# GNN, skip LSTM and graph-attention layers over 64 batches

A Trainium2 kernel in raw Bass, and a series of changes to it. Each change is traced through the code, then its result is given.

The kernel runs a graph convolution, a multi-skip LSTM and several residual graph layers over 64 batches, handled mostly in 16 groups of four. Each phase is one or more blocks in which the engines that it needs, among tensor, scalar, vector, gpsimd and sync, run their own slot or step sequences, so that one slot holds stages of several groups. Values are split into a high and a low float32r half, written in several phases by `take_hi` on the scalar engine and `take_lo` on the vector engine, and `mm3` combines the halves in three products. Buffers with a parity index alternate between two halves, and PSUM banks are shared between stages by index. Counting semaphores, waited on with values derived from the slot or step number, together with the order within each engine's queue, order producers, readers and rewrites.

## The inputs

The reference program's inputs, by name, type and shape:

~~~text
x: float32 [64, 128, 128]
adj: float32 [128, 128]
L0_gnn_Wg0: float32 [128, 128]
L0_gnn_bg0: float32 [128]
L0_gnn_Wg1: float32 [128, 128]
L0_gnn_bg1: float32 [128]
L0_gnn_Wih: float32 [4, 512, 128]
L0_gnn_Whh: float32 [4, 512, 128]
L0_gnn_bih: float32 [4, 512]
L0_gnn_bhh: float32 [4, 512]
L1_gnn_W1: float32 [256, 128]
L1_gnn_b1: float32 [256]
L1_gnn_g1: float32 [256]
L1_gnn_be1: float32 [256]
L1_gnn_W2: float32 [128, 256]
L1_gnn_b2: float32 [128]
L1_gnn_g2: float32 [128]
L1_gnn_be2: float32 [128]
L2_gnn_W_lin: float32 [128, 128]
L2_gnn_W_val: float32 [128, 128]
L2_gnn_a: float32 [4, 32]
L2_gnn_W_out: float32 [128, 128]
L2_gnn_src: int32 [256]
L2_gnn_dst: int32 [256]
L3_gnn_W1: float32 [128, 256]
L3_gnn_W2: float32 [256, 512]
L3_gnn_W3: float32 [512, 128]
~~~

## The kernel

This version passes the check below. Parts that the changes do not touch are left out, as marked.

~~~python
from contextlib import ExitStack
import concourse.bass as bass
from concourse import mybir
F32 = mybir.dt.float32
F32R = mybir.dt.float32r
I32 = mybir.dt.int32
ALU = mybir.AluOpType
ACT = mybir.ActivationFunctionType
B, T, D = 64, 128, 128
GB = 4
GN = GB * T
NG = B // GB
SKIPS = 4
E = 256
ET = E // 128
HEADS = 4
HD = D // HEADS
SLOPE = 0.2
EPS_NORM = 1e-5
EPS_LOG = 1e-8
NEG = -3.0e38
HI, LO = 0, 1
GNN = dict(Wg0=(0, 128), adjT=(128, 256), Wg1=(256, 384))
GNN_COLS = 384
LSTM_COLS = SKIPS * 2 * 4 * D
WHOLE = dict(L1W1=(0, 256), L1W2=(256, 512), WOUT=(512, 640), L3W3=(640, 1152))
WHOLE_COLS = 1152
LATE = dict(QV=(0, 256), L3W1=(256, 512), L3W2=(512, 1536))
LATE_COLS = 1536
V_BIH, V_BHH, V_B1, V_G1, V_BE1, V_B2, V_G2, V_BE2, V_A = 0, 16, 32, 34, 36, 38, 39, 40, 41
VEC_COLS = 42
def f32(ap):
    return ap.bitcast(F32)
# ... lines 34 to 44 left out
def slots(eng, depth, body, unroll=2):
    lead = (depth + 3) // 2 * 2
    for i in range(lead):
        body(i, i % 2)
    if lead % unroll:
        lead = unroll
    with eng.Fori(lead // unroll, NG // unroll) as turn:
        for k in range(unroll):
            body(unroll * turn + k, k % 2)
    for i in range(NG, NG + depth):
        body(i, i % 2)
def live(i, behind):
    return not isinstance(i, int) or 0 <= i - behind < NG
def wait(eng, sem, value):
    if not isinstance(value, int) or value > 0:
        eng.wait_ge(sem, value)
def group4(ap):
    return [ap[:, b * 128:(b + 1) * 128] for b in range(GB)]
def mm3(nc, out, wh, wl, xh, xl, start, stop):
    nc.tensor.matmul(out, wh, xh, start=start, stop=False)
    nc.tensor.matmul(out, wh, xl, start=False, stop=False)
    return nc.tensor.matmul(out, wl, xh, start=False, stop=stop)
# ... lines 67 to 70 left out
def take_hi(nc, out, psum, func=ACT.Copy):
    return nc.scalar.activation(out, psum, func)
def take_lo(nc, out, psum, hi, relu=False):
    if relu:
        return nc.vector.scalar_tensor_tensor(out=out, in0=psum, scalar=0.0, in1=f32(hi), op0=ALU.max, op1=ALU.subtract)
    return nc.vector.tensor_tensor(out, psum, f32(hi), ALU.subtract)
class Mem:
    pass
def build(nc, x, xt, adj, gnn_w, lstm_w, whole_w, late_w, vecs, bg0, bg1, src, dst, out):
    with ExitStack() as ctx:
        m = Mem()
        def sb(name, shape, dt=F32):
            return ctx.enter_context(nc.sbuf_tensor(name, shape, dt))
# ... lines 84 to 104 left out
        m.ps = ctx.enter_context(nc.psum_tensor("ps", [128, 8, 512], F32))
        with ExitStack() as hctx:
            m.lstm = hctx.enter_context(nc.sbuf_tensor("lstm", [128, 2, LSTM_COLS], F32R))
            m.H = hctx.enter_context(nc.sbuf_tensor("H", [128, 2, B, T], F32R))
            with ExitStack() as actx:
                m.lraw = actx.enter_context(nc.sbuf_tensor("lraw", [128, LSTM_COLS], F32))
                m.w_landed = actx.enter_context(nc.semaphore("w_landed"))
                m.bg0 = actx.enter_context(nc.sbuf_tensor("bg0b", [128, 128], F32))
                m.biasrow = actx.enter_context(nc.sbuf_tensor("biasrow", [128, 128], F32R))
                m.rowsum4 = actx.enter_context(nc.sbuf_tensor("rowsum4", [128, GN], F32R))
                m.xt = actx.enter_context(nc.sbuf_tensor("xt", [128, 2, GN], F32))
# ... lines 116 to 119 left out
        with nc.sbuf_tensor("pre1", [128, 2, B, T], F32) as m.pre1, nc.sbuf_tensor("pre2", [128, B, T], F32) as m.pre2:
# ... lines 121 to 123 left out
def setup(nc, m, xt, adj, gnn_w, lstm_w, vecs, bg0, bg1, src, dst):
    with ExitStack() as ctx:
        def sb(name, shape, dt=F32):
            return ctx.enter_context(nc.sbuf_tensor(name, shape, dt))
        def sem(name):
            return ctx.enter_context(nc.semaphore(name))
# ... lines 130 to 161 left out
        with nc.Block() as block:
            @block.sync
            def _(sp):
                sp.dma_start(m.gnn[:, :], gnn_w).then_inc(loaded, 16)
                sp.dma_start(adjn[:, :], adj).then_inc(loaded, 16)
                sp.dma_start(m.vec[:, :], vecs).then_inc(loaded, 16)
                sp.dma_start(m.bg0[:, :], bg0.partition_broadcast(128)).then_inc(loaded, 16)
                sp.dma_start(bg1b[:, :], bg1.partition_broadcast(128)).then_inc(loaded, 16)
                for k, ids in enumerate((src, dst)):
                    sp.dma_start(row_i[:, k, :], ids.partition_broadcast(128)).then_inc(loaded, 16)
                    sp.dma_start(col_i[:, k, :], ids.rearrange("(n a) -> n a", a=ET)).then_inc(loaded, 16)
                for g in range(2):
                    sp.dma_start(m.xt[:, g, :], xt[:, g * GN:(g + 1) * GN]).then_inc(x_landed, 16)
                sp.dma_start(m.lraw[:, :], lstm_w).then_inc(m.w_landed, 16)
                sp.wait_ge(x_landed, 32)
# ... lines 177 to 275 left out
            def _(act):
                act.wait_ge(dv, 16)
                nc.scalar.activation(dinv[:, 1:2], dinv[:, 0:1], ACT.Sqrt).then_inc(ac, 1)
                act.wait_ge(pe, 4)
                nc.scalar.activation(m.loga[:, :], ps[:, 5, 0:E], ACT.Ln, bias=eps_log[:, 0:1]).then_inc(ac, 1)
            @block.tensor
            def _(t_):
# ... lines 283 to 305 left out
                nc.tensor.matmul(ps[:, 4, 0:128], ones[:, :], m.gnn[:, GNN["adjT"][0]:GNN["adjT"][1]], start=True,
                                 stop=True).then_inc(pe, 1)
def l0_gnn(nc, m, xt, late_w):
    with ExitStack() as ctx:
        def sb(name, shape, dt=F32):
            return ctx.enter_context(nc.sbuf_tensor(name, shape, dt))
        def sem(name):
            return ctx.enter_context(nc.semaphore(name))
# ... lines 314 to 320 left out
        H = m.H[:, :, :, :].rearrange("p k (g b) t -> p k g (b t)", b=GB)
# ... lines 322 to 328 left out
        DEPTH = 3
        with nc.Block() as block:
            @block.sync
            def _(sp):
                sp.dma_start(late_raw[:, :, :].rearrange("p g c -> p (g c)"), late_w).then_inc(m.w_landed, 16)
                def slot(i, parity):
                    if not isinstance(i, int) or 2 <= i < NG:
                        sp.wait_ge(prod[0], i - 1)
                        sp.dma_start(m.xt[:, parity, :], xtd[:, i, :]).then_inc(landed[parity], 16)
                slots(sp, DEPTH, slot)
                for u in range(2):
                    sp.wait_ge(landed[u], 16 * (NG // 2 - 1))
            @block.tensor
            def _(pe):
                def slot(i, parity):
                    if live(i, 3):
                        pe.wait_ge(ah_lo, i - 2)
                        wait(pe, H_lo, i - 3)
                        nc.tensor.matmul(ps[:, 3, :], m.biasrow[:, :], m.rowsum4[:, :], start=True, stop=False)
                        mm3(nc, ps[:, 3, :], m.wg1[:, HI, :], m.wg1[:, LO, :], ah[:, HI, :], ah[:, LO, :], False,
                            True).then_inc(prod[3], 1)
                    if live(i, 2):
                        pe.wait_ge(h_ready, i - 1)
                        mm_each(nc, ps[:, 2, :], h, adj_t).then_inc(prod[2], 1)
                    if live(i, 1):
                        pe.wait_ge(xw_ready, i)
                        nc.tensor.matmul(ps[:, 1, :], adj_t, xw[:, :], start=True, stop=True).then_inc(prod[1], 1)
                    if live(i, 0):
                        wait(pe, landed[parity], 8 * (i - parity))
                        mm_each(nc, ps[:, 0, :], m.xt[:, parity, :], w0).then_inc(prod[0], 1)
                slots(pe, DEPTH, slot)
            @block.scalar
            def _(act):
                def slot(i, parity):
                    if live(i, 3):
                        act.wait_ge(prod[3], i - 2)
                        take_hi(nc, H[:, HI, i - 3, :], ps[:, 3, :], ACT.Relu).then_inc(H_hi, 1)
                    if live(i, 2):
                        act.wait_ge(prod[2], i - 1)
                        take_hi(nc, ah[:, HI, :], ps[:, 2, :]).then_inc(ah_hi, 1)
                    if live(i, 1):
                        act.wait_ge(prod[1], i)
                        nc.scalar.activation(h[:, :], ps[:, 1, :], ACT.Relu).then_inc(h_ready, 1)
                slots(act, DEPTH, slot)
            @block.vector
            def _(v):
                def slot(i, parity):
                    if live(i, 3):
                        v.wait_ge(H_hi, i - 2)
                        take_lo(nc, H[:, LO, i - 3, :], ps[:, 3, :], H[:, HI, i - 3, :], relu=True).then_inc(H_lo, 1)
                    if live(i, 2):
                        v.wait_ge(ah_hi, i - 1)
                        take_lo(nc, ah[:, LO, :], ps[:, 2, :], ah[:, HI, :]).then_inc(ah_lo, 1)
                    if live(i, 3):
                        if isinstance(i, int) and i == 3:
# ... lines 384 to 386 left out
                    if live(i, 0):
                        wait(v, prod[1], i)
                        v.wait_ge(prod[0], i + 1)
                        nc.vector.tensor_tensor(xw[:, :].rearrange("p (b d) -> p b d", b=GB),
# ... lines 391 to 395 left out
            def _(pool):
                def slot(i, parity):
                    if live(i, 3):
                        hold(pool, w_hi, i - 2, passed)
                        for w, raw in ((lstm, lraw), (later, late_raw)):
                            last = nc.gpsimd.tensor_tensor(w[:, LO, i - 3, :], raw[:, i - 3, :],
                                                           f32(w[:, HI, i - 3, :]), ALU.subtract)
                        last.then_inc(w_lo, 1)
                slots(pool, DEPTH, slot)
def l0_lstm(nc, m, x, whole_w):
    with ExitStack() as ctx:
        def sb(name, shape, dt=F32):
            return ctx.enter_context(nc.sbuf_tensor(name, shape, dt))
# ... lines 409 to 415 left out
        x_landed = ctx.enter_context(nc.semaphore("b_x"))
        ps = m.ps
        gate_prod, gate_act, cell_done, tanh_done, h_raw, h_hi, h_done, H_done, own, passed = [
            ctx.enter_context(nc.semaphore(f"b_{n}")) for n in ("gate_prod", "gate_act", "cell", "tanh", "h_raw", "h_hi", "h", "H", "own", "passed")]
        class Loop:
            def __init__(self, p, before):
                self.p, self.nw = p, T // p
                self.nb = {1: 4, 2: 8, 3: 8, 4: 16}[p]
# ... lines 424 to 439 left out
            def cols(self, ap):
                return ap.rearrange("a (b w) -> a b w", w=self.nw)
            def step(self, i, k):
                return self.steps * i + (self.step0 + k)
            def gate(self, i, k):
                return self.per * i + (self.gate0 + self.ahead[k])
            def own(self, i, k):
                return self.own_at[-1] * i + (self.own0 + self.own_at[k + 1])
            def last(self, i, k):
                if k:
                    return self, i, k - 1
                if isinstance(i, int) and i == 0:
                    return self.before and (self.before, self.before.turns - 1, self.before.steps - 1)
                return self, i - 1, self.steps - 1
# ... lines 454 to 463 left out
        with nc.Block() as block:
            @block.sync
            def _(sp):
                sp.dma_start(m.whole[:, :], whole_w).then_inc(x_landed, 16)
                for k in range(4):
                    c = slice(k * B // 4, (k + 1) * B // 4)
                    sp.dma_start(m.X[:, c, :], x[c].rearrange("b n d -> n b d")).then_inc(x_landed, 16)
                sp.wait_ge(x_landed, 16 * 5)
            @block.gpsimd
            def _(pool):
                def cut(L, i, k):
                    s, q = L.order[k]
                    if s == L.p - 1:
                        hi_, lo_ = [L.H[:, j, i, q, :, :, s] for j in (HI, LO)]
                        hold(pool, h_hi, L.step(i, k) + 1, passed)
                        nc.gpsimd.tensor_tensor(lo_, L.cols(hf[:, q, 0:L.n]), f32(hi_), ALU.subtract).then_inc(H_done, 1)
                all_steps(pool, cut)
            @block.tensor
            def _(pe):
                def step(L, i, k):
                    s, q = L.order[k]
                    first = isinstance(i, int) and k < 2
                    if L.before and first:
                        P = L.before
                        pe.wait_ge(H_done, P.end0 + (q + 1) * L.nb // P.nb)
                    if L.before or not first:
                        M, j, k1 = L.last(i, k)
                        pe.wait_ge(gate_act, M.gate(j, k1))
                    W = m.lstm[:, :, :].rearrange("a k (p w g c) -> a k p w g c", p=SKIPS, w=2, g=4)
                    xh, xl = [L.H[:, j, i, q, :, :, s] for j in (HI, LO)]
                    for g in L.gates[k]:
                        out_ = L.cols(ps[:, 4 * q + g, 0:L.n])
                        last = mm3(nc, out_, W[:, HI, L.p - 1, 0, g, :], W[:, LO, L.p - 1, 0, g, :], xh, xl, True, s == 0)
                        if s == 0:
                            last.then_inc(gate_prod, 1)
                    if s:
                        if L.before and isinstance(i, int) and k == 2:
                            pe.wait_ge(H_done, L.end0)
                        pe.wait_ge(h_done, L.kept * i + (L.kept0 + k - 1))
                        for g in L.gates[k]:
                            mm3(nc, ps[:, 4 * q + g, 0:L.n], W[:, HI, L.p - 1, 1, g, :], W[:, LO, L.p - 1, 1, g, :],
                                hs[:, q, HI, 0:L.n], hs[:, q, LO, 0:L.n], False, True).then_inc(gate_prod, 1)
                all_steps(pe, step)
            @block.scalar
            def _(act):
                def tanh_cell(L, i, k):
                    q = L.order[k][1]
                    act.wait_ge(cell_done, L.step(i, k) + 1)
                    nc.scalar.activation(tanc[:, q, 0:L.n], cell[:, q, 0:L.n], ACT.Tanh).then_inc(tanh_done, 1)
                def step(L, i, k):
                    q = L.order[k][1]
                    for j, g in enumerate(L.gates[k]):
                        if j == 2 and k and L.last(i, k):
                            tanh_cell(*L.last(i, k))
                        if g == 3 and (L.before or not (isinstance(i, int) and k < 2)):
                            act.wait_ge(h_raw, L.step(i, k - 1))
                        act.wait_ge(gate_prod, L.gate(i, k) + j + 1)
                        col = 4 * (L.p - 1) + g
                        nc.scalar.activation(gates[:, q, g, 0:L.n], ps[:, 4 * q + g, 0:L.n],
                                             ACT.Tanh if g == 2 else ACT.Sigmoid,
                                             bias=m.lbias[:, col:col + 1]).then_inc(gate_act, 1)
                    if k == 0 and L.last(i, k):
                        tanh_cell(*L.last(i, k))
                all_steps(act, step)
                L = loops[-1]
                tanh_cell(L, L.turns - 1, L.steps - 1)
            @block.vector
            def _(v):
                def state(L, i, k):
                    s, q = L.order[k]
                    v.wait_ge(tanh_done, L.step(i, k) + 1)
                    if k < 2:
                        wait(v, H_done, L.ends * i + (L.end0 + k - 1))
                    nc.vector.tensor_tensor(hf[:, q, 0:L.n], gates[:, q, 3, 0:L.n], tanc[:, q, 0:L.n],
                                            ALU.mult).then_inc(h_raw, 1)
                    if s == L.p - 1:
                        hi_, lo_ = [L.H[:, j, i, q, :, :, s] for j in (HI, LO)]
                        new = L.cols(hf[:, q, 0:L.n])
                    else:
                        hi_, lo_ = [hs[:, q, j, 0:L.n] for j in (HI, LO)]
                        new = hf[:, q, 0:L.n]
                    v.wait_ge(h_raw, L.step(i, k) + 1)
                    nc.vector.tensor_copy(hi_, new).then_inc(h_hi, 1)
                    if s < L.p - 1:
                        v.wait_ge(h_hi, L.step(i, k) + 1)
                        nc.vector.tensor_tensor(lo_, new, f32(hi_), ALU.subtract).then_inc(h_done, 1)
                def step(L, i, k):
                    s, q = L.order[k]
                    i_, f_, g_ = [gates[:, q, g, 0:L.n] for g in range(3)]
                    c_ = cell[:, q, 0:L.n]
                    v.wait_ge(gate_act, L.gate(i, k) + 2)
                    if s == 0:
                        nc.vector.tensor_tensor(c_, i_, g_, ALU.mult).then_inc(cell_done, 1)
                    else:
                        nc.vector.tensor_tensor(ig[:, q, 0:L.n], i_, g_, ALU.mult).then_inc(own, 1)
                    if L.last(i, k):
                        state(*L.last(i, k))
                    if s:
                        v.wait_ge(gate_act, L.gate(i, k) + 3)
                        nc.vector.tensor_tensor(fc[:, q, 0:L.n], f_, c_, ALU.mult).then_inc(own, 1)
                        v.wait_ge(own, L.own(i, k))
                        nc.vector.tensor_tensor(c_, ig[:, q, 0:L.n], fc[:, q, 0:L.n], ALU.add).then_inc(cell_done, 1)
                all_steps(v, step)
                L = loops[-1]
                state(L, L.turns - 1, L.steps - 1)
def finish_norm(nc, v, m, stats, ctx, tag, rec):
    chain = Chain(v, ctx.enter_context(nc.semaphore(f"{tag}_gather")))
    S = stats[:, :, :]
    t = ctx.enter_context(nc.sbuf_tensor(f"{tag}_t", [128, 2, B], F32))
# ... lines 573 to 590 left out
def add_and_count(nc, v, X, ps, stats, g, added, counted):
    nc.vector.tensor_tensor(X[:, g, :], ps, X[:, g, :], ALU.add).then_inc(added, 1)
    v.wait_ge(added, g + 1)
    S = stats[:, :, :].rearrange("p (g b) s -> p g b s", b=GB)
# ... lines 595 to 597 left out
def l0_residual(nc, m):
    with ExitStack() as ctx:
        hsum = ctx.enter_context(nc.sbuf_tensor("hsum", [128, 2, GN], F32))
        stats = ctx.enter_context(nc.sbuf_tensor("r_stats", [128, B, 6], F32))
        summed, turned, added, counted, rec, root, passed = [
            ctx.enter_context(nc.semaphore(f"r_{n}")) for n in ("sum", "turn", "add", "count", "rec", "root", "passed")]
        H = m.H[:, :, :, :].rearrange("p k (g b) t -> p k g (b t)", b=GB)
        X = m.X[:, :, :].rearrange("p (g b) d -> p g (b d)", b=GB)
        ps = m.ps
        DEPTH = 2
        with nc.Block() as block:
            @block.gpsimd
            def _(pool):
                def slot(i, parity):
                    if live(i, 0):
                        hold(pool, turned, i - 1, passed)
                        nc.gpsimd.tensor_tensor(hsum[:, parity, :], f32(H[:, HI, i, :]), f32(H[:, LO, i, :]),
                                                ALU.add).then_inc(summed, 1)
                slots(pool, DEPTH, slot, 4)
            @block.tensor
            def _(pe):
                def slot(i, parity):
                    if live(i, 1):
                        u = (parity + 1) % 2
                        wait(pe, added, i - 2)
                        pe.wait_ge(summed, i)
                        for o, h in zip(group4(ps[:, u, :]), group4(hsum[:, u, :])):
                            last = nc.tensor.transpose(o, h, m.ident[:, :])
                        last.then_inc(turned, 1)
                slots(pe, DEPTH, slot, 4)
            @block.vector
            def _(v):
                def slot(i, parity):
                    if live(i, 2):
                        v.wait_ge(turned, i - 1)
                        add_and_count(nc, v, X, ps[:, parity, :], stats, i - 2, added, counted)
                slots(v, DEPTH, slot, 4)
                v.wait_ge(counted, NG)
                finish_norm(nc, v, m, stats, ctx, "r", rec)
            @block.scalar
            def _(act):
                root_norm(nc, act, m, rec, root)
def late(m, name, k, a=0, b=None):
    c0, c1 = LATE[name]
    return m.late[:, k, c0 + a:(c1 if b is None else c0 + b)]
# ... lines 643 to 652 left out
def l1(nc, m):
    with ExitStack() as ctx:
        def sb(name, shape, dt=F32):
            return ctx.enter_context(nc.sbuf_tensor(name, shape, dt))
        def sem(name):
            return ctx.enter_context(nc.semaphore(name))
# ... lines 659 to 665 left out
        X = m.X[:, :, :].rearrange("p (g b) d -> p g (b d)", b=GB)
# ... lines 667 to 672 left out
        with nc.Block() as block:
            @block.vector
            def _(v):
                def slot(i, parity):
                    if live(i, 0):
                        wait(v, agged, i - 1)
                        wait(v, stored, i - 1)
                        norm_group(nc, m, xs[:, parity, :], X[:, i, :], i).then_inc(normed, 1)
                    if live(i, 2):
                        for t in range(2):
# ... lines 683 to 692 left out
            def _(act):
                def slot(i, parity):
                    if live(i, 1):
                        wait(act, wide, 2 * (i - 2))
                        act.wait_ge(agged, i)
                        nc.scalar.activation(agg[:, (parity + 1) % 2, :], ps[:, 0, :], ACT.Copy).then_inc(copied, 1)
                    if live(i, 2):
                        for t in range(2):
# ... lines 701 to 703 left out
                    if live(i, 0):
                        act.wait_ge(normed, i + 1)
                        nc.scalar.activation(X[:, i, :], xs[:, parity, :], ACT.Copy).then_inc(stored, 1)
                slots(act, 2, slot)
                for t in range(2):
# ... lines 709 to 711 left out
            def _(pe):
                def slot(i, parity):
                    if live(i, 1):
                        pe.wait_ge(normed, i)
                        wait(pe, copied, i - 1)
                        mm_each(nc, ps[:, 0, :], xs[:, (parity + 1) % 2, :], m.ahat[:, :]).then_inc(agged, 1)
                    if live(i, 2):
                        g = i - 2
                        pe.wait_ge(copied, g + 1)
                        wait(pe, kept, 2 * (g - 1))
                        for t in range(2):
                            nc.tensor.matmul(ps[:, 2 * parity + 2 + t, :], whole(m, "L1W1", t), agg[:, parity, :],
                                             start=True, stop=True).then_inc(wide, 1)
                slots(pe, 2, slot)
        hid = sb("c_hid", [128, 2, 2, GN])
        relu, prod, kept2, counted2, rec2, root2, chs2 = [sem(f"c2_{n}") for n in (
            "relu", "prod", "kept", "counted", "rec", "root", "chain")]
        with nc.Block() as block:
            @block.scalar
            def _(act):
                def slot(i, parity):
                    if live(i, 0):
                        wait(act, prod, i - 1)
                        for t in range(2):
                            nc.scalar.activation(hid[:, parity, t, :], pre1[:, t, i, :], ACT.Relu, bias=coef[:, 1, t:t + 1],
                                                 scale=coef[:, 0, t:t + 1]).then_inc(relu, 1)
                slots(act, 1, slot, 4)
                act.wait_ge(rec2, 1)
                nc.scalar.activation(tmp[:, 2, 4:5], tmp[:, 2, 3:4], ACT.Sqrt).then_inc(root2, 1)
            @block.vector
            def _(v):
                def slot(i, parity):
                    if live(i, 1):
                        v.wait_ge(prod, i)
                        nc.vector.tensor_scalar(pre2[:, i - 1, :], ps[:, (parity + 1) % 2, :], m.vec[:, V_B2:V_B2 + 1],
                                                None, ALU.add).then_inc(kept2, 1)
                        v.wait_ge(kept2, i)
                        nc.vector.bn_stats(st2[:, i - 1, :], pre2[:, i - 1, :]).then_inc(counted2, 1)
                slots(v, 1, slot, 4)
                v.wait_ge(counted2, NG)
                batch_coef(nc, v, 1, Chain(v, chs2), st2[:, :, :].rearrange("p g s -> p (g s)"),
                           m.vec[:, V_G2:V_G2 + 1], m.vec[:, V_BE2:V_BE2 + 1], coef[:, 0, 2:3], coef[:, 1, 2:3],
                           tmp[:, 2, :], rec2, root2)
            @block.tensor
            def _(pe):
                def slot(i, parity):
                    if live(i, 1):
                        q = (parity + 1) % 2
                        pe.wait_ge(relu, 2 * i)
                        wait(pe, kept2, i - 2)
                        for t in range(2):
                            last = nc.tensor.matmul(ps[:, q, :], whole(m, "L1W2", t), hid[:, q, t, :], start=t == 0,
                                                    stop=t == 1)
                        last.then_inc(prod, 1)
                slots(pe, 1, slot, 4)
# ... lines 767 to 769 left out
        with nc.Block() as block:
            @block.scalar
            def _(act):
                def slot(i, parity):
                    if live(i, 0):
                        wait(act, turned, i - 1)
                        nc.scalar.activation(z[:, parity, :], pre2[:, i, :], ACT.Identity, bias=coef[:, 1, 2:3],
                                             scale=coef[:, 0, 2:3]).then_inc(scaled, 1)
                slots(act, 1, slot, 4)
                root_norm(nc, act, m, rec3, root3)
            @block.tensor
            def _(pe):
                def slot(i, parity):
                    if live(i, 0):
                        wait(pe, added, i - 1)
                        pe.wait_ge(scaled, i + 1)
                        for o, c in zip(group4(ps[:, parity, :]), group4(z[:, parity, :])):
                            last = nc.tensor.transpose(o, c, m.ident[:, :])
                        last.then_inc(turned, 1)
                slots(pe, 1, slot, 4)
            @block.vector
            def _(v):
                def slot(i, parity):
                    if live(i, 1):
                        v.wait_ge(turned, i)
                        add_and_count(nc, v, X, ps[:, (parity + 1) % 2, :], stats, i - 1, added, counted3)
                slots(v, 1, slot, 4)
                v.wait_ge(counted3, NG)
                finish_norm(nc, v, m, stats, ctx, "c", rec3)
def l2(nc, m):
    with ExitStack() as ctx:
        def sb(name, shape, dt=F32, c=ctx):
            return c.enter_context(nc.sbuf_tensor(name, shape, dt))
        def sem(name):
            return ctx.enter_context(nc.semaphore(name))
        V = sb("V", [128, 2, NG, GB, D], F32R)
        se = sb("se", [128, 2, E])
        pack = sb("d_pack", [GB * HEADS, 2, E])
        attn = sb("attn", [128, ET, NG, GB * HEADS])
        stats = sb("d_stats", [128, B, 6])
        X = m.X[:, :, :].rearrange("p (g b) d -> p g (b d)", b=GB)
        mean = m.mean[:, :].rearrange("p (g b) -> p g b", b=GB)
        rstd = m.rstd[:, :].rearrange("p (g b) -> p g b", b=GB)
        ps = m.ps
        passed = sem("d_passed")
        with ExitStack() as c1:
            xc = sb("d_xc", [128, GN], F32, c1)
            xs = sb("d_xs", [128, 2, GN], F32, c1)
            xt = sb("d_xt", [128, 2, 2, GN], F32R, c1)
            q = sb("d_q", [128, 2, 2, GB, D], F32R, c1)
            z2 = sb("d_z2", [128, GB, E], F32, c1)
            lz = sb("d_lz", [128, 2, GB, E], F32, c1)
            centred, normed, copied, turned, thi, tlo, qv, qvhi, qvlo, summed, sloped, leaked, scored, saved, moved0, moved1 = [
                sem(f"d1_{n}") for n in ("centred", "normed", "copied", "turned", "thi", "tlo", "qv", "qvhi", "qvlo",
                                         "summed", "sloped", "leaked", "scored", "saved", "moved0", "moved1")]
            moved = (moved0, moved1)
            qvp = ps[:, 2:4, :].rearrange("p k (b w d) -> p (k b) w d", b=2, w=2)
            sums = ps[:, 4:6, :].rearrange("p k (b e) -> p (k b) e", b=2)
            Q_, V_ = 0, 1
            with nc.Block() as block:
                @block.sync
                def _(sp):
                    for g in range(NG):
                        p0 = g % (NG // 2) * GB * HEADS
                        sp.wait_ge(saved, g + 1)
                        sp.dma_start(se[p0:p0 + GB * HEADS, g // (NG // 2), :], pack[:, g % 2, :]).then_inc(moved[g % 2], 16)
                    for u in range(2):
                        sp.wait_ge(moved[u], 16 * NG // 2)
# ... lines 838 to 853 left out
                    slots(pool, 5, slot)
                @block.tensor
                def _(pe):
                    def slot(i, parity):
                        if live(i, 4):
                            pe.wait_ge(qvlo, 2 * (i - 4) + 2)
                            wait(pe, leaked, i - 4)
                            for b in range(GB):
                                nc.tensor.matmul(sums[:, b, :], q[:, parity, HI, b, :], m.st[:, :], start=True, stop=False)
                                last = nc.tensor.matmul(sums[:, b, :], q[:, parity, LO, b, :], m.st[:, :], start=False,
                                                        stop=True)
                            last.then_inc(summed, 1)
                        if live(i, 1):
                            q_ = (parity + 1) % 2
                            pe.wait_ge(normed, i)
                            for o, c in zip(group4(ps[:, q_, :]), group4(xs[:, q_, :])):
                                last = nc.tensor.transpose(o, c, m.ident[:, :])
                            last.then_inc(turned, 1)
                        if live(i, 2):
                            pe.wait_ge(tlo, i - 1)
                            wait(pe, qvlo, 2 * (i - 2))
                            for b, (h_, l_) in enumerate(zip(group4(xt[:, parity, HI, :]), group4(xt[:, parity, LO, :]))):
                                last = mm3(nc, ps[:, 2 + b // 2, (b % 2) * 256:(b % 2) * 256 + 256], h_, l_,
                                           late(m, "QV", HI), late(m, "QV", LO), True, True)
                            last.then_inc(qv, 1)
                        if live(i, 5):
                            u = (parity + 1) % 2
                            pe.wait_ge(leaked, i - 4)
                            wait(pe, saved, i - 6)
                            for b in range(GB):
                                last = nc.tensor.matmul(ps[0:GB * HEADS, 6 + u, 0:E], m.score[:, b, :], lz[:, u, b, :],
                                                        start=b == 0, stop=b == GB - 1)
                            last.then_inc(scored, 1)
                    slots(pe, 5, slot)
                @block.scalar
                def _(act):
                    def slot(i, parity):
                        if live(i, 4):
                            act.wait_ge(summed, i - 3)
                            nc.scalar.activation(z2[:, :, :], sums, ACT.Copy, scale=SLOPE).then_inc(sloped, 1)
                        if live(i, 1):
                            q_ = (parity + 1) % 2
                            act.wait_ge(turned, i)
                            take_hi(nc, xt[:, q_, HI, :], ps[:, q_, :]).then_inc(thi, 1)
                        if live(i, 2):
                            act.wait_ge(qv, i - 1)
                            take_hi(nc, V[:, HI, i - 2, :, :], qvp[:, :, V_, :]).then_inc(qvhi, 1)
                            take_hi(nc, q[:, parity, HI, :, :], qvp[:, :, Q_, :]).then_inc(qvhi, 1)
                        if live(i, 1):
                            nc.scalar.activation(X[:, i - 1, :], xs[:, (parity + 1) % 2, :],
                                                 ACT.Copy).then_inc(copied, 1)
                    slots(act, 5, slot)
                @block.vector
                def _(v):
                    def slot(i, parity):
                        if live(i, 4):
                            v.wait_ge(sloped, i - 3)
                            wait(v, scored, i - 5)
                            nc.vector.tensor_tensor(lz[:, parity, :, :], sums, z2[:, :, :], ALU.max).then_inc(leaked, 1)
                        if live(i, 1):
                            q_ = (parity + 1) % 2
                            v.wait_ge(thi, i)
                            take_lo(nc, xt[:, q_, LO, :], ps[:, q_, :], xt[:, q_, HI, :]).then_inc(tlo, 1)
                        if live(i, 2):
                            v.wait_ge(qvhi, 2 * (i - 2) + 2)
                            take_lo(nc, V[:, LO, i - 2, :, :], qvp[:, :, V_, :], V[:, HI, i - 2, :, :]).then_inc(qvlo, 1)
                            take_lo(nc, q[:, parity, LO, :, :], qvp[:, :, Q_, :], q[:, parity, HI, :, :]).then_inc(qvlo, 1)
                        if live(i, 5):
                            u = (parity + 1) % 2
                            v.wait_ge(scored, i - 4)
                            wait(v, moved[u], 8 * (i - 5 - u))
                            nc.vector.tensor_copy(pack[:, u, :], ps[0:GB * HEADS, 6 + u, 0:E]).then_inc(saved, 1)
                    slots(v, 5, slot)
        with ExitStack() as c2:
            pre = sb("s_pre", [128, 2, E], F32, c2)
            top = sb("s_top", [128, 2, E], F32, c2)
            ex = sb("s_ex", [128, 2, E], F32, c2)
            dv, pe_s, ac = sem("d2_dv"), sem("d2_pe"), sem("d2_ac")
            at_ = attn[:, :, :, :].rearrange("p t g s -> p t (g s)")
            with nc.Block() as block:
# ... lines 934 to 955 left out
                def _(pe):
                    pe.wait_ge(dv, 12)
                    for t in range(ET):
                        for k in range(2):
                            last = nc.tensor.transpose(ps[:, 1, (t * 2 + k) * 128:(t * 2 + k + 1) * 128],
                                                       ex[:, k, t * 128:(t + 1) * 128], m.ident[:, :])
                    last.then_inc(pe_s, 1)
                @block.scalar
                def _(act):
                    act.wait_ge(dv, 6)
                    nc.scalar.activation(ex[:, :, :], se[:, :, :], ACT.Exp).then_inc(ac, 1)
        with ExitStack() as c3:
# ... lines 968 to 971 left out
            with nc.Block() as block:
                @block.tensor
                def _(pe):
                    def slot(i, parity):
# ... lines 976 to 982 left out
                        if live(i, 0):
                            wait(pe, weighed, i - 1)
                            for t in range(ET):
                                w = m.dstn[:, t * 128:(t + 1) * 128]
# ... lines 987 to 991 left out
                        if live(i, 2):
                            pe.wait_ge(copied, i - 1)
                            wait(pe, added, i - 2)
                            mm_each(nc, ps[:, 5, :], y, whole(m, "WOUT")).then_inc(out_, 1)
                    slots(pe, 2, slot)
                @block.vector
                def _(v):
                    def slot(i, parity):
                        if live(i, 0):
                            v.wait_ge(taken, i + 1)
                            wait(v, summed, i - 1)
                            for t in range(ET):
                                last = nc.vector.tensor_tensor(
# ... lines 1005 to 1015 left out
                def _(act):
                    def slot(i, parity):
                        if live(i, 2):
                            act.wait_ge(summed, i - 1)
                            nc.scalar.activation(y[:, :], ps[:, 4, :], ACT.Copy).then_inc(copied, 1)
                    slots(act, 2, slot)
                    root_norm(nc, act, m, rec, root)
def l3(nc, m, out):
    with ExitStack() as ctx:
        def sb(name, shape, dt=F32):
            return ctx.enter_context(nc.sbuf_tensor(name, shape, dt))
        def sem(name):
            return ctx.enter_context(nc.semaphore(name))
# ... lines 1029 to 1038 left out
        X = m.X[:, :, :].rearrange("p (g b) d -> p g (b d)", b=GB)
        S = stats[:, :, :].rearrange("p (g b) s -> p g b s", b=GB)
# ... lines 1041 to 1047 left out
        BEHIND = (1, 1, 1, 2, 2)
        PARTS = (1, 2, 2, 4, 1)
        RELU = (False, True, False, True, False)
        BANK = ((0,), (1, 2), (3, 1), (4, 5, 6, 7), (5,))
        LAST_BANK = 3
        LAST, NEXT = "last", "next"
        ORDER = [(0, 0), (3, 0), LAST, (3, 1), (1, 0), (1, 1), (3, 2), (3, 3), (2, 0), (2, 1), NEXT, (4, 0)]
        DEPTH = 4
        BUF = (ax, h1, a1, h2, s3)
        def pair(s, part):
            return [BUF[s][:, k, :] if PARTS[s] == 1 else BUF[s][:, k, part, :] for k in (HI, LO)]
        def count(s, k, g):
            return PARTS[s] * g + k + 1
# ... lines 1061 to 1086 left out
        with nc.Block() as block:
            @block.tensor
            def _(pe):
                def slot(i, parity):
                    for what in ORDER:
                        if what == NEXT:
                            continue
                        if what == LAST:
                            if live(i, 3):
                                pe.wait_ge(lo[4], i - 2)
                                mm3(nc, ps[:, LAST_BANK, :], m.adj2s[:, HI, :], m.adj2s[:, LO, :], s3[:, HI, :], s3[:, LO, :],
                                    True, True).then_inc(last_prod, 1)
                            continue
                        s, k = what
# ... lines 1101 to 1107 left out
                        if (s, k) == (2, 0):
                            wait(pe, added, i - 2)
                        product(s, k).then_inc(prod[s], 1)
                slots(pe, DEPTH, slot)
            @block.scalar
            def _(act):
                def slot(i, parity):
                    for what in ORDER:
                        if what == NEXT and live(i, 0):
                            act.wait_ge(normed, i + 1)
                            nc.scalar.activation(X[:, i, :], xs[:, :], ACT.Copy).then_inc(copied, 1)
                        if what in (NEXT, LAST) or not live(i, BEHIND[what[0]]):
                            continue
                        s, k = what
                        act.wait_ge(prod[s], count(s, k, i - BEHIND[s]))
                        if RELU[s]:
                            nc.scalar.activation(BUF[s][:, k, :], ps[:, BANK[s][k], :], ACT.Relu).then_inc(hi[s], 1)
                        else:
                            take_hi(nc, pair(s, k)[HI], ps[:, BANK[s][k], :]).then_inc(hi[s], 1)
                slots(act, DEPTH, slot)
# ... lines 1128 to 1178 left out
            def _(sp):
                def slot(i, parity):
                    if live(i, 4):
                        sp.wait_ge(written, i - 3)
                        sp.dma_start(outd[:, i - 4, :, :], res[:, parity, :].rearrange("p (b d) -> p b d", b=GB)
                                     ).then_inc(stored[parity], 16)
                slots(sp, DEPTH, slot)
                for u in range(2):
                    sp.wait_ge(stored[u], 16 * NG // 2)
def kernel(**inputs):
# ... lines 1189 to 1209 left out
    for name, arr in arrays.items():
        arr = np.ascontiguousarray(arr)
        feed[f"in_{name}"] = arr
        args.append(nc.dram_tensor(f"in_{name}", arr.shape, mb.dt.from_np(arr.dtype), kind="ExternalInput").ap())
    args.append(nc.dram_tensor("out", (64, 128, 128), mb.dt.float32, kind="ExternalOutput").ap())
# ... lines 1215 to 1218 left out
~~~

## The check

Each version is built for the chip and then run in the instruction-level simulator with its race detector on. The run must end, and the outputs must be finite and agree with the reference within bounds. A version can fail by a data race (a PSUM bank conflict among them), a semaphore race, a deadlock, NaN or inf, wrong values, a read of memory that it has not written, or a refusal by the build. The simulator fills memory that was never written with NaN and refuses most reads of bytes that still belong to an earlier tile.

## Change 1, to the kernel above

~~~diff
--- before.py
+++ after.py
@@ -815,7 +815,7 @@
         with ExitStack() as c1:
             xc = sb("d_xc", [128, GN], F32, c1)
             xs = sb("d_xs", [128, 2, GN], F32, c1)
-            xt = sb("d_xt", [128, 2, 2, GN], F32R, c1)
+            xt = sb("d_xt", [128, 2, GN], F32R, c1)
             q = sb("d_q", [128, 2, 2, GB, D], F32R, c1)
             z2 = sb("d_z2", [128, GB, E], F32, c1)
             lz = sb("d_lz", [128, 2, GB, E], F32, c1)
@@ -872,7 +872,7 @@
                         if live(i, 2):
                             pe.wait_ge(tlo, i - 1)
                             wait(pe, qvlo, 2 * (i - 2))
-                            for b, (h_, l_) in enumerate(zip(group4(xt[:, parity, HI, :]), group4(xt[:, parity, LO, :]))):
+                            for b, (h_, l_) in enumerate(zip(group4(xt[:, HI, :]), group4(xt[:, LO, :]))):
                                 last = mm3(nc, ps[:, 2 + b // 2, (b % 2) * 256:(b % 2) * 256 + 256], h_, l_,
                                            late(m, "QV", HI), late(m, "QV", LO), True, True)
                             last.then_inc(qv, 1)
@@ -894,7 +894,7 @@
                         if live(i, 1):
                             q_ = (parity + 1) % 2
                             act.wait_ge(turned, i)
-                            take_hi(nc, xt[:, q_, HI, :], ps[:, q_, :]).then_inc(thi, 1)
+                            take_hi(nc, xt[:, HI, :], ps[:, q_, :]).then_inc(thi, 1)
                         if live(i, 2):
                             act.wait_ge(qv, i - 1)
                             take_hi(nc, V[:, HI, i - 2, :, :], qvp[:, :, V_, :]).then_inc(qvhi, 1)
@@ -911,9 +911,8 @@
                             wait(v, scored, i - 5)
                             nc.vector.tensor_tensor(lz[:, parity, :, :], sums, z2[:, :, :], ALU.max).then_inc(leaked, 1)
                         if live(i, 1):
-                            q_ = (parity + 1) % 2
                             v.wait_ge(thi, i)
-                            take_lo(nc, xt[:, q_, LO, :], ps[:, q_, :], xt[:, q_, HI, :]).then_inc(tlo, 1)
+                            take_lo(nc, xt[:, LO, :], ps[:, (parity + 1) % 2, :], xt[:, HI, :]).then_inc(tlo, 1)
                         if live(i, 2):
                             v.wait_ge(qvhi, 2 * (i - 2) + 2)
                             take_lo(nc, V[:, LO, i - 2, :, :], qvp[:, :, V_, :], V[:, HI, i - 2, :, :]).then_inc(qvlo, 1)
~~~

The change makes `xt` single-buffered, dropping its parity dimension, and updates the QV products, `take_hi` and `take_lo` to use the one buffer. Two things are to be checked: whether `take_hi` for group `i - 1` overwrites `xt[:, HI, :]` only after the QV products of group `i - 2` have read it, and whether `take_lo` overwrites `xt[:, LO, :]` only after those same reads.

In slot `i` the tensor engine transposes group `i - 1` behind `pe.wait_ge(normed, i)`, and only then reaches `pe.wait_ge(tlo, i - 1)` and the QV products of group `i - 2`. In slot 2 `turned` becomes 2 while group 0's products still stand behind it. The scalar engine runs `act.wait_ge(turned, i)` and `take_hi` in slot 2 ahead of `act.wait_ge(qv, i - 1)`.

Group 0's `xt[:, HI, :]` has an earlier reader: the vector engine's slot 1 `take_lo`, which waits for `thi` at 1 and raises `tlo`. Group 1's transposes stand ahead of slot 2's `pe.wait_ge(tlo, i - 1)` on the tensor queue, so `turned` at 2 does not carry `tlo` at 1. Group 1's `take_hi` can overwrite the high half during that subtraction. This read is met before the products' equally unprotected read, because they start only after its `tlo`.

For the low half, slot 2's `take_lo` waits for `thi` at 2 and stands before `v.wait_ge(qvhi, 2 * (i - 2) + 2)`. Nothing there waits for group 0's products, so the low half is exposed as well.

Verdict: it fails with a data race.

Result: the version failed with a data race.

~~~text
RaceCondition: Single-core race (core 0)
WRITE(d_xt) without proper synchronization with prior op READ(d_xt) which is DVE instruction #790, but this WRITE is only synchronized with DVE instructions through #789.
Prior Instruction I-5530 : DVE TensorTensor wait:S[d1_thi]>=1 out=[dt.float32r@d_xt_set+512:[[1024, 128], [1, 512]]] in=[dt.float32@ps_set:[[4096, 128], [1, 512]], dt.float32@d_xt_set:[[1024, 128], [1, 512]]] op=AluOpType.subtract  update:S[d1_tlo]++1
Current Instruction I-5414 : ACT Activation wait:S[d1_turned]>=2 out=[dt.float32r@d_xt_set:[[1024, 128], [1, 512]]] in=[dt.float32@ps_set+512:[[4096, 128], [1, 512]], 0, 1, 0] func=ActivationFunctionType.Copy  update:S[d1_thi]++1
~~~

## Change 2, to the kernel above

~~~diff
--- before.py
+++ after.py
@@ -497,8 +497,6 @@
                         if s == 0:
                             last.then_inc(gate_prod, 1)
                     if s:
-                        if L.before and isinstance(i, int) and k == 2:
-                            pe.wait_ge(H_done, L.end0)
                         pe.wait_ge(h_done, L.kept * i + (L.kept0 + k - 1))
                         for g in L.gates[k]:
                             mm3(nc, ps[:, 4 * q + g, 0:L.n], W[:, HI, L.p - 1, 1, g, :], W[:, LO, L.p - 1, 1, g, :],
~~~

The change removes the tensor engine's wait on `H_done` for `L.end0` at `k == 2` in the LSTM steps. Two things are to be checked: whether the `h_done` waits, through the `H_done` waits in `state`, order all writes of the previous loop before later turns read `L.H`, and whether the wait under `first` covers every `L.H` slice that the first turn reads.

The removed line stood under `if s:` at `k == 2`, so only loops with `p` of at least 2 reached it. In turn 0 at `k = 1`, `state` runs `wait(v, H_done, L.ends * i + (L.end0 + k - 1))`, whose value is `L.end0`: all increments of the earlier loops. Behind it on the vector queue, since `s` is 0 and below `p - 1`, comes the `h_done` increment that reaches `L.kept0 + 2`. The tensor engine's step `k = 3` waits for that same number, and every later turn stands behind step 3. `H_done` rises with the pool's low-half write, which reads the high half, so both halves are complete.

Turn 0 waits at `k = 0` and `k = 1` for `P.end0 + (q + 1) * L.nb // P.nb`. With `nb` 8 after 4, these are 2 and 4 increments, covering 8 and 16 batches. `L.H[:, j, i, q, :, :, s]` at turn 0 holds exactly half `q`'s 8 batches. A larger `s` picks other window positions of those batches, so steps from `k = 2` on read finished slices.

Verdict: it passes the check.

Result: the version passed the check.

## Change 3, to the kernel above

~~~diff
--- before.py
+++ after.py
@@ -486,6 +486,8 @@
                     if L.before and first:
                         P = L.before
                         pe.wait_ge(H_done, P.end0 + (q + 1) * L.nb // P.nb)
+                    elif L.before and isinstance(i, int) and k == 2:
+                        pe.wait_ge(H_done, L.end0)
                     if L.before or not first:
                         M, j, k1 = L.last(i, k)
                         pe.wait_ge(gate_act, M.gate(j, k1))
@@ -512,11 +514,11 @@
                     nc.scalar.activation(tanc[:, q, 0:L.n], cell[:, q, 0:L.n], ACT.Tanh).then_inc(tanh_done, 1)
                 def step(L, i, k):
                     q = L.order[k][1]
+                    if L.before or not (isinstance(i, int) and k < 2):
+                        act.wait_ge(h_raw, L.step(i, k - 1))
                     for j, g in enumerate(L.gates[k]):
                         if j == 2 and k and L.last(i, k):
                             tanh_cell(*L.last(i, k))
-                        if g == 3 and (L.before or not (isinstance(i, int) and k < 2)):
-                            act.wait_ge(h_raw, L.step(i, k - 1))
                         act.wait_ge(gate_prod, L.gate(i, k) + j + 1)
                         col = 4 * (L.p - 1) + g
                         nc.scalar.activation(gates[:, q, g, 0:L.n], ps[:, 4 * q + g, 0:L.n],
@@ -815,7 +817,7 @@
         with ExitStack() as c1:
             xc = sb("d_xc", [128, GN], F32, c1)
             xs = sb("d_xs", [128, 2, GN], F32, c1)
-            xt = sb("d_xt", [128, 2, 2, GN], F32R, c1)
+            xt = sb("d_xt", [128, 2, GN], F32R, c1)
             q = sb("d_q", [128, 2, 2, GB, D], F32R, c1)
             z2 = sb("d_z2", [128, GB, E], F32, c1)
             lz = sb("d_lz", [128, 2, GB, E], F32, c1)
@@ -863,19 +865,19 @@
                                 last = nc.tensor.matmul(sums[:, b, :], q[:, parity, LO, b, :], m.st[:, :], start=False,
                                                         stop=True)
                             last.then_inc(summed, 1)
+                        if live(i, 2):
+                            pe.wait_ge(tlo, i - 1)
+                            wait(pe, qvlo, 2 * (i - 2))
+                            for b, (h_, l_) in enumerate(zip(group4(xt[:, HI, :]), group4(xt[:, LO, :]))):
+                                last = mm3(nc, ps[:, 2 + b // 2, (b % 2) * 256:(b % 2) * 256 + 256], h_, l_,
+                                           late(m, "QV", HI), late(m, "QV", LO), True, True)
+                            last.then_inc(qv, 1)
                         if live(i, 1):
                             q_ = (parity + 1) % 2
                             pe.wait_ge(normed, i)
                             for o, c in zip(group4(ps[:, q_, :]), group4(xs[:, q_, :])):
                                 last = nc.tensor.transpose(o, c, m.ident[:, :])
                             last.then_inc(turned, 1)
-                        if live(i, 2):
-                            pe.wait_ge(tlo, i - 1)
-                            wait(pe, qvlo, 2 * (i - 2))
-                            for b, (h_, l_) in enumerate(zip(group4(xt[:, parity, HI, :]), group4(xt[:, parity, LO, :]))):
-                                last = mm3(nc, ps[:, 2 + b // 2, (b % 2) * 256:(b % 2) * 256 + 256], h_, l_,
-                                           late(m, "QV", HI), late(m, "QV", LO), True, True)
-                            last.then_inc(qv, 1)
                         if live(i, 5):
                             u = (parity + 1) % 2
                             pe.wait_ge(leaked, i - 4)
@@ -891,17 +893,15 @@
                         if live(i, 4):
                             act.wait_ge(summed, i - 3)
                             nc.scalar.activation(z2[:, :, :], sums, ACT.Copy, scale=SLOPE).then_inc(sloped, 1)
-                        if live(i, 1):
-                            q_ = (parity + 1) % 2
-                            act.wait_ge(turned, i)
-                            take_hi(nc, xt[:, q_, HI, :], ps[:, q_, :]).then_inc(thi, 1)
                         if live(i, 2):
                             act.wait_ge(qv, i - 1)
                             take_hi(nc, V[:, HI, i - 2, :, :], qvp[:, :, V_, :]).then_inc(qvhi, 1)
                             take_hi(nc, q[:, parity, HI, :, :], qvp[:, :, Q_, :]).then_inc(qvhi, 1)
                         if live(i, 1):
-                            nc.scalar.activation(X[:, i - 1, :], xs[:, (parity + 1) % 2, :],
-                                                 ACT.Copy).then_inc(copied, 1)
+                            q_ = (parity + 1) % 2
+                            act.wait_ge(turned, i)
+                            take_hi(nc, xt[:, HI, :], ps[:, q_, :]).then_inc(thi, 1)
+                            nc.scalar.activation(X[:, i - 1, :], xs[:, q_, :], ACT.Copy).then_inc(copied, 1)
                     slots(act, 5, slot)
                 @block.vector
                 def _(v):
@@ -910,14 +910,13 @@
                             v.wait_ge(sloped, i - 3)
                             wait(v, scored, i - 5)
                             nc.vector.tensor_tensor(lz[:, parity, :, :], sums, z2[:, :, :], ALU.max).then_inc(leaked, 1)
-                        if live(i, 1):
-                            q_ = (parity + 1) % 2
-                            v.wait_ge(thi, i)
-                            take_lo(nc, xt[:, q_, LO, :], ps[:, q_, :], xt[:, q_, HI, :]).then_inc(tlo, 1)
                         if live(i, 2):
                             v.wait_ge(qvhi, 2 * (i - 2) + 2)
                             take_lo(nc, V[:, LO, i - 2, :, :], qvp[:, :, V_, :], V[:, HI, i - 2, :, :]).then_inc(qvlo, 1)
                             take_lo(nc, q[:, parity, LO, :, :], qvp[:, :, Q_, :], q[:, parity, HI, :, :]).then_inc(qvlo, 1)
+                        if live(i, 1):
+                            v.wait_ge(thi, i)
+                            take_lo(nc, xt[:, LO, :], ps[:, (parity + 1) % 2, :], xt[:, HI, :]).then_inc(tlo, 1)
                         if live(i, 5):
                             u = (parity + 1) % 2
                             v.wait_ge(scored, i - 4)
~~~

The change single-buffers `xt`, puts each slot's QV stage before its transpose stage on three engines, moves the `h_raw` wait to the step's start and adds an earlier `H_done` wait. Two things are to be checked: whether `turned` orders `xt`'s rewrite after the QV products that read it, and whether the earlier `h_raw` and `H_done` waits need only work already issuable when they are reached.

In slot `i` the tensor engine now issues the QV products of group `i - 2` before the transposes of group `i - 1`. The Trainium skill's page "TensorE: Matmul & The Clock Gate" states that matmuls complete in program order, so `turned` at `i` means those products have read both halves of `xt`. They had waited for `tlo` at `i - 1`, so `take_lo` of group `i - 2` has read the high half too. `take_hi` waits for `turned`, and `take_lo` follows through `thi`. No circle arises: the products need `tlo` from slot `i - 1`, whose transposes are already issued.

For a step of global index G, the scalar engine's moved wait needs `h_raw` at G - 1, meaning `state` of step G - 2. The vector engine runs that in step G - 1, needing two gates of step G - 1 and the tanh of G - 2, both issued by the scalar engine within step G - 1. `H_done` at `L.end0` needs the previous loop's last `state`, which runs in step `k = 0` of the new loop. The tensor engine has issued that step before `k == 2`.

Verdict: it passes the check.

Result: the version passed the check.

## Change 4, to the kernel above

~~~diff
--- before.py
+++ after.py
@@ -515,8 +515,6 @@
                     for j, g in enumerate(L.gates[k]):
                         if j == 2 and k and L.last(i, k):
                             tanh_cell(*L.last(i, k))
-                        if g == 3 and (L.before or not (isinstance(i, int) and k < 2)):
-                            act.wait_ge(h_raw, L.step(i, k - 1))
                         act.wait_ge(gate_prod, L.gate(i, k) + j + 1)
                         col = 4 * (L.p - 1) + g
                         nc.scalar.activation(gates[:, q, g, 0:L.n], ps[:, 4 * q + g, 0:L.n],
~~~

The change removes the scalar engine's wait on `h_raw` before the activation that writes gate 3 in the LSTM steps. Two things are to be checked: whether at `k < 2` another wait orders the write of `gates[:, q, 3, 0:L.n]` after `state` has read its previous contents, and whether at `s > 0` `gate_prod` gives that order through the tensor engine's `h_done` wait.

At turn 1, `k = 0`, the scalar engine writes `gates[:, 0, 3, 0:L.n]`. The previous contents are half 0's last gate 3 of turn 0, read by `state` in `nc.vector.tensor_tensor(hf[:, q, 0:L.n], gates[:, q, 3, 0:L.n], ...`. That read waits on `tanh_done`, which the scalar engine raises in `tanh_cell`, one step before this rewrite. The rewrite's remaining wait is `gate_prod`. At `s == 0` the tensor engine raises that after `pe.wait_ge(gate_act, M.gate(j, k1))`, which counts activations of earlier steps. The last `cell_done` that the scalar engine has awaited, in that same `tanh_cell`, was raised ahead of this read on the vector queue. The activation can therefore overwrite gate 3 while `state` is still multiplying it.

At `s > 0` the products that raise `gate_prod` follow `pe.wait_ge(h_done, L.kept * i + (L.kept0 + k - 1))`, which counts the states through step `k - 2`, the same half's previous one. That state's `h_done` comes after its `h_raw`, so its gate 3 read is finished and this place holds. The unordered rewrite at `k < 2` remains, and `hf` can mix two steps' output gates.

Verdict: it fails with a data race.

Result: the version failed with a data race.

~~~text
RaceCondition: Single-core race (core 0)
WRITE(gates) without proper synchronization with prior op READ(gates) which is DVE instruction #146, but this WRITE is only synchronized with DVE instructions through #144.
Prior Instruction I-2563 : DVE TensorTensor wait:S[b_tanh]>=1 out=[dt.float32@hf_set:[[1024, 128], [1, 512]]] in=[dt.float32@gates_set+1536:[[4096, 128], [1, 512]], dt.float32@tanc_set:[[1024, 128], [1, 512]]] op=AluOpType.mult  update:S[b_h_raw]++1
Current Instruction I-2060 : ACT Activation wait:S[b_gate_prod]>=R[Activation_tmp_2057] out=[dt.float32@gates_set+1536:[[4096, 128], [1, 512]]] in=[dt.float32@ps_set+1536:[[4096, 128], [1, 512]], dt.float32@lbias_set+3:[[16, 128], [1, 1]], 1, 0] func=ActivationFunctionType.Sigmoid  update:S[b_gate_act]++1
~~~

## Change 5, on top of change 3

~~~diff
--- before.py
+++ after.py
@@ -486,8 +486,6 @@
                     if L.before and first:
                         P = L.before
                         pe.wait_ge(H_done, P.end0 + (q + 1) * L.nb // P.nb)
-                    elif L.before and isinstance(i, int) and k == 2:
-                        pe.wait_ge(H_done, L.end0)
                     if L.before or not first:
                         M, j, k1 = L.last(i, k)
                         pe.wait_ge(gate_act, M.gate(j, k1))
@@ -499,8 +497,6 @@
                         if s == 0:
                             last.then_inc(gate_prod, 1)
                     if s:
-                        if L.before and isinstance(i, int) and k == 2:
-                            pe.wait_ge(H_done, L.end0)
                         pe.wait_ge(h_done, L.kept * i + (L.kept0 + k - 1))
                         for g in L.gates[k]:
                             mm3(nc, ps[:, 4 * q + g, 0:L.n], W[:, HI, L.p - 1, 1, g, :], W[:, LO, L.p - 1, 1, g, :],
~~~

The change removes both of the tensor engine's waits on `H_done` for `L.end0` at `k == 2`, leaving the one under `first`. Two things are to be checked: whether `state`'s `H_done` wait, carried by `h_done`, precedes every later-turn read of `L.H`, and whether the wait under `first` covers the `L.H` slices that all steps of the first turn read.

For a loop with `L.before` and `p` of at least 2, the `state` of turn 0 passes `wait(v, H_done, L.ends * i + (L.end0 + k - 1))` with `L.end0 - 1` at `k = 0` and `L.end0` at `k = 1`. Both have `s = 0`, below `p - 1`, so each ends in a `then_inc(h_done, 1)`. The second increment gives `L.kept0 + 2`, exactly what the tensor engine awaits at `k = 3` of turn 0. Turn 1 and later turns are queued after that step, so their reads of `L.H` begin with every write of the previous loop counted. A count in `H_done` includes the high half, since the pool subtracts it to form the low one.

Steps `k = 2` and `k = 3` of turn 0 read half 0 and half 1 at `s = 1`. The same halves were awaited at `k = 0` and `k = 1` with `P.end0 + (q + 1) * L.nb // P.nb`. For `nb` 16 behind 8 that is 2 and 4 increments, or 16 and 32 batches: each half in full, at every `s`. Later steps of that turn read the same two halves at larger `s`.

Verdict: it passes the check.

Result: the version passed the check.

## Change 6, to the kernel above

~~~diff
--- before.py
+++ after.py
@@ -891,10 +891,6 @@
                         if live(i, 4):
                             act.wait_ge(summed, i - 3)
                             nc.scalar.activation(z2[:, :, :], sums, ACT.Copy, scale=SLOPE).then_inc(sloped, 1)
-                        if live(i, 1):
-                            q_ = (parity + 1) % 2
-                            act.wait_ge(turned, i)
-                            take_hi(nc, xt[:, q_, HI, :], ps[:, q_, :]).then_inc(thi, 1)
                         if live(i, 2):
                             act.wait_ge(qv, i - 1)
                             take_hi(nc, V[:, HI, i - 2, :, :], qvp[:, :, V_, :]).then_inc(qvhi, 1)
~~~

The change removes the scalar engine's stage in `l2` that waits on `turned`, copies the transposed group into `xt[:, q_, HI, :]` and increments `thi`. Two things are to be checked: whether the vector engine's `v.wait_ge(thi, i)` can still be satisfied, and whether `xt[:, parity, HI, :]` is written before the QV products read it.

The removed activation carried the `then_inc(thi, 1)` counted by `v.wait_ge(thi, i)`, one per group. The vector engine's slot 1 asks for 1 and the count stays 0, so that engine stops before its first `take_lo`.

The high half of `xt` loses its writer. The QV products do not read it, because `pe.wait_ge(tlo, i - 1)` in slot 2 asks for 1 and `take_lo`, which raises `tlo`, is stopped.

The scalar engine is not stopped yet. In slot 1 its parts for `live(i, 4)` and `live(i, 2)` are inactive, which leaves `nc.scalar.activation(X[:, i - 1, :], xs[:, (parity + 1) % 2, :],` as its first instruction of the block. The removed `act.wait_ge(turned, i)` guarded that read as well: `turned` at 1 follows transposes that had waited for `normed` at 1, the signal that `xs` is filled. Now group 0's copy issues with no wait and reads `d_xs`, newly allocated in `l2`, before this phase has filled it. This comes ahead of the stall, which shows only once every engine has run out of work.

Verdict: it reads memory that it has not written, or goes out of bounds.

Result: the version read memory that it had not written, or went out of bounds.

~~~text
RuntimeError: Attempt to read data for sbuf tensor d_xs (id: 95) accessed memory that's potentially conflicting with
  - pre2 (line 120, 
~~~
